# A change to a kernel

A Trainium2 kernel in raw Bass. Each change is traced through the code before it is run; then its result is given, and at the end why.

## The inputs

From the reference program:

~~~python
kernel_name = 'mk_decoder_postln_d4_seqx_r4_c4b520'
~~~

The reference program's inputs, by name, type and shape:

~~~text
x: float32 [8, 256, 256]
ctx_1024: float32 [8, 77, 256]
L0_attn_qkv_w: float32 [256, 768]
L0_attn_qkv_b: float32 [768]
L0_attn_w1_write: float32 [256, 64]
L0_attn_w2_write: float32 [256, 64]
L0_attn_w1_read: float32 [256, 64]
L0_attn_w2_read: float32 [256, 64]
L0_attn_kv_geo_w: float32 [256, 512]
L0_attn_out_w: float32 [256, 256]
L0_attn_out_b: float32 [256]
L0_attn_kv_gate: float32 []
L0_attn_mem_scale: float32 [16]
L0_attn_decay_logits: float32 [16]
L0_xattn_ln1_w: float32 [256]
L0_xattn_ln1_b: float32 [256]
L0_xattn_ln2_w: float32 [256]
L0_xattn_ln2_b: float32 [256]
L0_xattn_Wq: float32 [256, 1024]
L0_xattn_Wkv: float32 [256, 2048]
L0_xattn_Wo: float32 [1024, 256]
L0_ffn_router_w: float32 [256, 8]
L0_ffn_w1: float32 [8, 256, 256]
L0_ffn_w2: float32 [8, 256, 256]
L0_ffn_shared_gate_up: float32 [256, 512]
L0_ffn_shared_down: float32 [256, 256]
L0_ffn_shared_gate_w: float32 [256, 1]
L1_attn_Wq: float32 [256, 256]
L1_attn_bq: float32 [256]
L1_attn_Wk: float32 [256, 256]
L1_attn_bk: float32 [256]
L1_attn_Wv: float32 [256, 256]
L1_attn_bv: float32 [256]
L1_xattn_ln1_g: float32 [256]
L1_xattn_ln1_b: float32 [256]
L1_xattn_ln2_g: float32 [256]
L1_xattn_ln2_b: float32 [256]
L1_xattn_Wq: float32 [256, 1024]
L1_xattn_Wkv: float32 [256, 2048]
L1_xattn_Wo: float32 [1024, 256]
L1_ffn_expert_sel: float32 [16, 256]
L1_ffn_keys: float32 [16, 256, 64]
L1_ffn_values: float32 [16, 64, 256]
L1_ffn_route_scale: float32 [1]
L2_attn_Wq_w: float32 [256, 256]
L2_attn_Wq_b: float32 [256]
L2_attn_Wk_w: float32 [256, 256]
L2_attn_Wk_b: float32 [256]
L2_attn_Wv_w: float32 [256, 256]
L2_attn_Wv_b: float32 [256]
L2_attn_Wo_w: float32 [256, 256]
L2_attn_Wo_b: float32 [256]
L2_xattn_Wq: float32 [256, 256]
L2_xattn_bq: float32 [256]
L2_xattn_Wk: float32 [256, 256]
L2_xattn_bk: float32 [256]
L2_xattn_Wv: float32 [256, 256]
L2_xattn_bv: float32 [256]
L2_xattn_Wp: float32 [256, 256]
L2_xattn_bp: float32 [256]
L2_ffn_rhs: float32 [256, 256]
L3_attn_W_in: float32 [1024, 256]
L3_attn_b_in: float32 [1024]
L3_attn_W_gate: float32 [512, 256]
L3_attn_b_gate: float32 [512]
L3_attn_W_out: float32 [256, 512]
L3_attn_b_out: float32 [256]
L3_attn_A_log: float32 [512, 16]
L3_attn_B_mat: float32 [512, 16]
L3_attn_C_mat: float32 [512, 16]
L3_attn_D_vec: float32 [512]
L3_xattn_Wq: float32 [256, 256]
L3_xattn_bq: float32 [256]
L3_xattn_Wk: float32 [256, 256]
L3_xattn_bk: float32 [256]
L3_xattn_Wv: float32 [256, 256]
L3_xattn_bv: float32 [256]
L3_xattn_Wo: float32 [256, 256]
L3_xattn_bo: float32 [256]
L3_ffn_gate_w: float32 [256, 8]
L3_ffn_w1: float32 [8, 256, 1024]
L3_ffn_w2: float32 [8, 1024, 256]
~~~

## The kernel

This version passes the check below. Parts that the changes do not touch are left out, as marked.

~~~python
from contextlib import ExitStack
import numpy as np
import concourse.bass as bass
from concourse import mybir
F32 = mybir.dt.float32
BF16 = mybir.dt.bfloat16
I32 = mybir.dt.int32
U32 = mybir.dt.uint32
ALU = mybir.AluOpType
ACT = mybir.ActivationFunctionType
AX = mybir.AxisListType
P = 128
B = 8
T = 256
D = 256
C = D // P
TT = T // P
# ... lines 18 to 23 left out
EPS = 1e-5
MASKED = -1e30
BANK = 512
# ... lines 27 to 35 left out
CAP = 320
E3 = 8
F3 = 1024
ZERO_ROW = E3 * CAP
# ... lines 40 to 49 left out
CONST = columns([("ident", 128), ("causal", 128), ("causal_t", 128), ("block", 128), ("tri", 128), ("ones", 128),
# ... lines 51 to 73 left out
def part(image, table, name, chunks=None):
    at, n = table[name]
    v = image[:, at:at + n]
    return v.rearrange("p (c n) -> p c n", c=chunks) if chunks else v
def tail_dve(nc, S, dve, meanwhile=None):
    for tt in range(TT):
        nc.vector.bn_stats(S.bst[:, tt, :], S.ysb[:, tt, :])
    dve.drain()
    for tt in range(TT):
        last = nc.vector.bn_aggr(S.mv[:, tt, :], S.bst[:, tt, :])
    last.then_inc(S.ln_stat, 1)
    if meanwhile:
        meanwhile()
    dve.wait_ge(S.ln_rstd, 1)
    dve.sem_inc(S.ln_rstd, -1)
    dve.wait_ge(S.yn_free, 2)
    dve.sem_inc(S.yn_free, -2)
    for tt in range(TT):
        last = nc.vector.tensor_scalar(S.yn[:, tt, :], S.ysb[:, tt, :], S.mv[:, tt, 0:1], S.rstd[:, tt:tt + 1],
                                       ALU.subtract, ALU.mult)
    last.then_inc(S.yn_ready_pe, 1)
    dve.drain().then_inc(S.yn_ready_pool, 1)
def pool_rstd(nc, S, pool):
    pool.wait_ge(S.ln_stat, 1)
    pool.sem_inc(S.ln_stat, -1)
    nc.gpsimd.tensor_scalar(S.rstd[:], S.mv[:, :, 1], EPS, None, ALU.add)
    pool.drain()
    nc.gpsimd.tensor_tensor(S.rstd[:], S.rstd[:], part(S.const, CONST, "neg_half")[:, 0:TT], ALU.pow)\
        .then_inc(S.ln_rstd, 1)
# ... lines 103 to 111 left out
        for tt in range(TT):
# ... lines 113 to 121 left out
def pool_residual(nc, S, pool, b, bias=None):
# ... lines 123 to 128 left out
        for tt in range(TT):
            last = nc.gpsimd.tensor_tensor(S.xres[:, tt, :], S.x_nat[:, bass.ds(b * TT + tt, 1), :].rearrange("p a d -> p (a d)"), bias, ALU.add)
        last.then_inc(S.xres_ready, 1)
def dve_output(nc, S, dve, slot, meanwhile=None):
# ... lines 133 to 140 left out
def sync_x(nc, S, sp, b):
    sp.wait_ge(S.xc_free, 1)
    sp.sem_inc(S.xc_free, -1)
    sp.dma_start(S.xc[:, :, 1:1 + T], S.x_t[:, :, bass.ds(b * T, T)]).then_inc(S.xc_ready, 16)
# ... lines 145 to 198 left out
def attention16(nc, S, k, scale, mask=None, cross=False, out=True, geometry=False):
# ... lines 200 to 212 left out
    with ExitStack() as ctx:
        def sb(name, shape, dt=F32):
            return ctx.enter_context(nc.sbuf_tensor(f"{name}_{k}", shape, dt))
# ... lines 216 to 218 left out
        prob = sb("prob", [P, 2, HU * T])
# ... lines 220 to 251 left out
        def _(pe):
# ... lines 253 to 282 left out
            def transposes(u, half):
                qt, g = units[u]
                if u == 0 and half == 0:
                    pe.wait_ge(S.t_free[0], 1)
                    pe.sem_inc(S.t_free[0], -1)
                    pe.wait_ge(S.t_free[1], 1)
                    pe.sem_inc(S.t_free[1], -1)
                if u >= NU - 2 and half == 0:
                    pe.sem_inc(S.r_free[u % 2], 1)
                n = len(key_range(qt)) * kn
                for i in range(len(key_range(qt))):
                    for t in range(2 * half, 2 * half + 2):
                        last = nc.tensor.transpose(S.T[0:kn, half, (2 * i + t % 2) * P:(2 * i + t % 2 + 1) * P],
                                                   prob[:, u % 2, t * n + i * kn:t * n + (i + 1) * kn], S.ident)
                return last
# ... lines 298 to 333 left out
            def coordinates(tt):
# ... lines 335 to 339 left out
                before = S.xc[:, :, tt * P:(tt + 1) * P]
# ... lines 341 to 462 left out
        def _(act):
            act.wait_ge(S.weights_ready[k], 16)
            def exps(u):
                n = len(key_range(units[u][0])) * kn
                for t in range(HU):
                    last = nc.scalar.activation(prob[:, u % 2, t * n:(t + 1) * n], S.R[:, u % 2, t * n:(t + 1) * n], ACT.Exp,
                                                bias=neg_max[:, u % 2, t:t + 1])
# ... lines 470 to 516 left out
            def keys():
# ... lines 518 to 520 left out
                for h in range(HT):
                    nc.scalar.activation(k_own[:, 1, h, :], S.R[:, 1, BANK:BANK + key_tiles * kn], ACT.Identity,
                                         bias=bk_own[:, h:h + 1], scale=part(S.const, CONST, "head")[:, h:h + 1])
# ... lines 524 to 560 left out
        def _(dve):
# ... lines 562 to 623 left out
            def naturals():
# ... lines 625 to 637 left out
                flat = line[:].rearrange("p t w h i -> p (t w) (h i)")
# ... lines 639 to 658 left out
            def gates():
# ... lines 660 to 686 left out
                for a in range(2):
                    for tt in range(TT):
                        gate = mem[:, tt, :].unsqueeze(2).to_broadcast([P, H, DH16])
# ... lines 690 to 735 left out
        def _(pool):
            pool.wait_ge(S.weights_ready[k], 16)
            def roots():
                if geometry:
                    pool.wait_ge(S.norm_sum, 1)
                    pool.sem_inc(S.norm_sum, -1)
                    flat = norm2[:].rearrange("p t w h -> p (t w h)")
                    nc.gpsimd.tensor_tensor(flat, flat, part(S.const, CONST, "half"), ALU.pow).then_inc(S.norm_root, 1)
            bias = part(W, TB, "bo") if out else None
# ... lines 745 to 753 left out
def perceiver(nc, S, k):
# ... lines 755 to 763 left out
    with ExitStack() as ctx:
        def sb(name, shape, dt=F32):
            return ctx.enter_context(nc.sbuf_tensor(f"{name}_{k}", shape, dt))
# ... lines 767 to 776 left out
        prob = sb("prob", [P, 2, 2, XK])
# ... lines 778 to 813 left out
            def transposes(u, i):
                if u == 0 and i == 0:
                    pe.wait_ge(S.t_free[0], 1)
                    pe.sem_inc(S.t_free[0], -1)
                    pe.wait_ge(S.t_free[1], 1)
                    pe.sem_inc(S.t_free[1], -1)
                if u >= NU - 2 and i == 0:
                    pe.sem_inc(S.r_free[u % 2], 1)
                for c, n, first in KC:
                    last = nc.tensor.transpose(S.T[0:n, i, c * P:(c + 1) * P], prob[:, u % 2, i, first:first + n], S.ident)
                return last
# ... lines 825 to 930 left out
        def _(act):
# ... lines 932 to 939 left out
            def exps(u):
                for i in range(2):
                    last = nc.scalar.activation(prob[:, u % 2, i, :], S.R[:, u % 2, i * BANK:i * BANK + XK], ACT.Exp,
                                                bias=neg_max[:, u % 2, i:i + 1])
# ... lines 944 to 1081 left out
            nc.gpsimd.tensor_tensor(crs[:], crs[:], part(S.const, CONST, "neg_half")[:, 0:len(LC)], ALU.pow).then_inc(S.ctx_rstd, 1)
# ... lines 1083 to 1087 left out
def dve_top(nc, S, dve, gate, prob, top, index, index_f, pick, n, experts):
    for tt in range(TT):
        nc.vector.max(top[:, tt, :], prob[:, tt, :])
    dve.drain()
    for tt in range(TT):
# ... lines 1093 to 1096 left out
    iota = part(S.const, CONST, "iota")[:, 0:experts]
    for tt in range(TT):
# ... lines 1099 to 1103 left out
def moe_silu(nc, S, k):
    W, TB = S.arena[k % 2], PACK[k]
    E, FC = 8, 2
    with ExitStack() as ctx:
        def sb(name, shape, dt=F32):
            return ctx.enter_context(nc.sbuf_tensor(f"{name}_{k}", shape, dt))
        prob = sb("prob", [P, TT, E])
        logit = sb("logit", [P, TT, E + 1])
        nmax = sb("nmax", [P, TT])
        total = sb("total", [P, TT])
        shared_gate = sb("shared_gate", [P, TT])
        top = sb("top", [P, TT, 8])
        index = sb("index", [P, TT, 8], U32)
        index_f = sb("index_f", [P, TT, 8])
        pick = sb("pick", [P, TT, 2, E])
        gate = sb("gate", [P, TT, E])
        hid = sb("hid", [P, 2, FC * T])
# ... lines 1121 to 1129 left out
        def _(pe):
            w1 = part(W, TB, "w1", E * C)
            w2 = part(W, TB, "w2", E * FC)
# ... lines 1133 to 1183 left out
        def _(act):
            act.wait_ge(S.weights_ready[k], 16)
            with act.Fori(0, B) as b:
                act.wait_ge(S.max_ready, 1)
                act.sem_inc(S.max_ready, -1)
                for tt in range(TT):
                    nc.scalar.activation(prob[:, tt, :], logit[:, tt, 0:E], ACT.Exp, bias=nmax[:, tt:tt + 1],
                                         accum_out=total[:, tt:tt + 1])
# ... lines 1192 to 1209 left out
        def _(dve):
            with dve.Fori(0, B) as b:
# ... lines 1212 to 1229 left out
                def add(slot, scale):
# ... lines 1231 to 1258 left out
def moe_relu(nc, S, k):
    W, TB = S.arena[k % 2], PACK[k]
    E, EH, CHOSEN = 16, 64, 4
    HC = E * EH // P
    with ExitStack() as ctx:
        def sb(name, shape, dt=F32):
            return ctx.enter_context(nc.sbuf_tensor(f"{name}_{k}", shape, dt))
        prob = sb("prob", [P, TT, E])
        top = sb("top", [P, TT, 8])
        index = sb("index", [P, TT, 8], U32)
        index_f = sb("index_f", [P, TT, 8])
        pick = sb("pick", [P, TT, CHOSEN, E])
        gate = sb("gate", [P, TT, E])
        total = sb("total", [P, TT])
        hid = sb("hid", [P, TT, E * EH])
# ... lines 1274 to 1383 left out
def int8_product(nc, S, k):
    W, TB = S.arena[k % 2], PACK[k]
    with ExitStack() as ctx:
        def sb(name, shape, dt=F32):
            return ctx.enter_context(nc.sbuf_tensor(f"{name}_{k}", shape, dt))
# ... lines 1389 to 1491 left out
def selective_scan(nc, S, k):
    W, TB = S.arena[k % 2], PACK[k]
# ... lines 1494 to 1497 left out
    with ExitStack() as ctx:
        def sb(name, shape, dt=F32):
            return ctx.enter_context(nc.sbuf_tensor(f"{name}_{k}", shape, dt))
# ... lines 1501 to 1609 left out
        def _(dve):
            for s in range(2):
                nc.vector.memset(decay[:, s, :].rearrange("p (b t) -> p b t", b=B)[:, :, 0:1], 0.0).then_inc(S.decay_free, 1)
            with dve.Fori(0, CT) as ct:
# ... lines 1614 to 1617 left out
                for n in range(NS):
# ... lines 1619 to 1622 left out
                    nc.vector.tensor_tensor_scan(state[:, n % 2, :], decay[:, n % 2, :], u[:], 0.0, ALU.mult, ALU.add)\
# ... lines 1624 to 1630 left out
                nc.vector.scalar_tensor_tensor(xp[:], xp[:], part(w, SCAN, "d"), S.R[:].rearrange("p s n -> p (s n)"),
                                               ALU.mult, ALU.add).then_inc(S.r_free[0], 1)
                dve.drain()
                tile = gated[:, bass.ds(ct, 1), :].rearrange("p a n -> p (a n)")
# ... lines 1635 to 1637 left out
            with dve.Fori(0, B) as b:
                dve.wait_ge(S.y_full, 1)
                dve.sem_inc(S.y_full, -1)
                dve.sem_inc(S.xc_free, 1)
                dve.wait_ge(S.xres_ready, 1)
                dve.sem_inc(S.xres_ready, -1)
                nc.vector.tensor_tensor(S.ysb[:], S.O[:, 0, :].rearrange("p (t d) -> p t d", t=TT), S.xres[:], ALU.add)\
                    .then_inc(S.o_free[0], 1)
                dve.drain().then_inc(S.xres_free, 1)
                tail_dve(nc, S, dve)
        @block.gpsimd
        def _(pool):
            pool.sem_inc(S.state_used, 2)
            pool.sem_inc(S.scan_w_free, 1)
            with pool.Fori(0, CT) as ct:
                pool.wait_ge(S.scan_w_pool, 1)
                pool.sem_inc(S.scan_w_pool, -1)
                nc.gpsimd.tensor_tensor(bc[:], part(w, SCAN, "b"), part(w, SCAN, "c0"), ALU.mult)
                pool.drain()
                for n in range(NS):
                    last = nc.gpsimd.tensor_scalar(diag[:, n, :], S.ident, bc[:, n:n + 1], None, ALU.mult)
                last.then_inc(S.diag_ready, 1)
            pool.wait_ge(S.weights_ready[k], 16)
            with pool.Fori(0, B) as b:
                pool_residual(nc, S, pool, b, part(W, TB, "bo"))
                tail_pool(nc, S, pool, b)
# ... lines 1664 to 1693 stand in the diff
        xe = sb("xe", [P, 2, 3, D])
# ... lines 1695 to 1701 stand in the diff
            def weights(e, s):
                sp.dma_start(w1[:, s, :, :], S.w1_dram[bass.ds(e * P, P), :].rearrange("p (c f) -> p c f", c=C)).then_inc(S.ew_ready[s], 16)
                sp.dma_start(w2[:, s, :, :], S.w2_dram[bass.ds(e * P, P), :].rearrange("p (c f) -> p c f", c=FC)).then_inc(S.ew_ready[s], 16)
            def rows(e, s):
                sp.wait_ge(S.xe_free[s], 1)
                sp.sem_inc(S.xe_free[s], -1)
                sp.dma_start(xe[:, s, 0:2, :], S.xe_dram[bass.ds(e * CAP, 2 * P), :].rearrange("(t p) d -> p t d", p=P)).then_inc(S.xe_ready[s], 16)
                sp.dma_start(xe[0:CAP - 2 * P, s, 2, :], S.xe_dram[bass.ds(e * CAP + 2 * P, CAP - 2 * P), :]).then_inc(S.xe_ready[s], 16)
            sp.wait_ge(S.zeros_ready, 1)
            sp.sem_inc(S.zeros_ready, -1)
# ... lines 1712 to 1910 stand in the diff
                        dve.sem_inc(S.h_full_up, -1)
                        nc.vector.tensor_scalar(hid[:, 2 * j:2 * j + 2, :], S.R[:, 1, :].rearrange("p (i n) -> p i n", i=2)[:, :, 0:CAP],
                                                0.0, None, ALU.max).then_inc(S.r_free[1], 1)
                    dve.wait_ge(S.y_full, 1)
                    dve.sem_inc(S.y_full, -1)
                    dve.wait_ge(S.ye_free, 1)
                    dve.sem_inc(S.ye_free, -1)
# ... lines 1918 to 1967 stand in the diff
    with ExitStack() as ctx:
        S = Shared()
        def sb(name, shape, dt=F32):
            return ctx.enter_context(nc.sbuf_tensor(name, shape, dt))
        def sem(name):
            return ctx.enter_context(nc.semaphore(name))
        def sems(name, n=2):
            return [sem(f"{name}{i}") for i in range(n)]
        S.s_full = sem("s_full")
        S.max_ready = sem("max_ready")
        S.p_ready = sem("p_ready")
        S.t_full = sem("t_full")
        S.t_full_act = sem("t_full_act")
        S.pt_ready = sem("pt_ready")
        S.o_full = sem("o_full")
        S.q_full = sem("q_full")
# ... lines 1984 to 1989 stand in the diff
        S.at_full = sem("at_full")
        S.yt_full = sem("yt_full")
        S.ln_stat = sem("ln_stat")
        S.ln_rstd = sem("ln_rstd")
        S.yn_ready_pe = sem("yn_ready_pe")
        S.yn_ready_pool = sem("yn_ready_pool")
        S.yn_free = sem("yn_free")
        S.xres_ready = sem("xres_ready")
        S.xres_free = sem("xres_free")
        S.xc_ready = sem("xc_ready")
        S.xc_free = sem("xc_free")
        S.setup_act = sem("setup_act")
        S.setup_dve = sem("setup_dve")
        S.lines_full = sem("lines_full")
        S.nat_full = sem("nat_full")
        S.line_ready = sem("line_ready")
        S.lt_full = sem("lt_full")
        S.inc_full = sem("inc_full")
        S.k_nat_ready = sem("k_nat_ready")
        S.lr_full = sem("lr_full")
        S.lines_sb = sem("lines_sb")
        S.nat_geo = sem("nat_geo")
        S.inc_free = sem("inc_free")
        S.inc_ready = sem("inc_ready")
        S.mem_ready = sem("mem_ready")
        S.gate_exp = sem("gate_exp")
        S.norm_sum = sem("norm_sum")
        S.norm_root = sem("norm_root")
        S.ctx_ready = sem("ctx_ready")
        S.ctx_stat = sem("ctx_stat")
        S.ctx_rstd = sem("ctx_rstd")
        S.ctx_norm_ready = sem("ctx_norm_ready")
        S.ctx_nt_ready = sem("ctx_nt_ready")
        S.lat_ready = sem("lat_ready")
        S.lat_t_ready = sem("lat_t_ready")
        S.k_sb = sem("k_sb")
        S.hid_free = sem("hid_free")
        S.h_ready = sem("h_ready")
        S.sg_ready = sem("sg_ready")
        S.sh_ready = sem("sh_ready")
        S.scan_w = sem("scan_w")
        S.scan_w_pe = sem("scan_w_pe")
        S.scan_w_act = sem("scan_w_act")
        S.scan_w_pool = sem("scan_w_pool")
        S.scan_w_free = sem("scan_w_free")
        S.diag_ready = sem("diag_ready")
        S.state_ready = sem("state_ready")
        S.state_used = sem("state_used")
        S.xp_ready = sem("xp_ready")
        S.decay_ready = sem("decay_ready")
        S.decay_free = sem("decay_free")
        S.zeros_ready = sem("zeros_ready")
        S.slots_clear = sem("slots_clear")
        S.to_ready = sem("to_ready")
        S.to_free = sem("to_free")
        S.scattered = sem("scattered")
        S.dispatched = sem("dispatched")
        S.combined = sem("combined")
        S.gathered = sem("gathered")
        S.ye_free = sem("ye_free")
        S.ye_ready = sem("ye_ready")
        S.out_stored = sem("out_stored")
        S.r_free = sems("r_free")
        S.t_free = sems("t_free")
        S.o_free = sems("o_free")
        S.ew_ready = sems("ew_ready")
        S.ew_free = sems("ew_free")
        S.xe_ready = sems("xe_ready")
        S.xe_free = sems("xe_free")
        S.ye_stored = sems("ye_stored")
        S.weights_ready = sems("weights_ready", len(PACK))
        loaded = ctx.enter_context(nc.semaphore("loaded"))
        set_up = ctx.enter_context(nc.semaphore("set_up"))
        S.x_nat = sb("x_nat", [P, B * TT, D])
        S.x_t = sb("x_t", [P, C, N])
        S.ctx_t = sb("ctx_t", [P, C, B * CTX])
        S.const = sb("const", [P, sum(n for _, n in CONST.values())])
        S.masks = sb("masks", [P, 2, P], BF16)
        ident_b = sb("ident_b", [P, P], BF16)
        S.arena = [sb(f"arena{i}", [P, W_COLS]) for i in range(2)]
        S.xc = sb("xc", [P, C, 1 + T])
        S.xres = sb("xres", [P, TT, D])
        S.ysb = sb("ysb", [P, TT, D])
        S.yn = sb("yn", [P, TT, D])
        S.bst = sb("bst", [P, TT, 6])
        S.mv = sb("mv", [P, TT, 2])
        S.rstd = sb("rstd", [P, TT])
        S.ident = part(S.const, CONST, "ident")
        S.ident_b = ident_b[:]
        S.R = ctx.enter_context(nc.psum_tensor("R", [P, 2, 2 * BANK], F32))
        S.T = ctx.enter_context(nc.psum_tensor("T", [P, 2, BANK], F32))
        S.O = ctx.enter_context(nc.psum_tensor("O", [P, 2, BANK], F32))
        S.packs = [dram[f"pack{i}"] for i in range(len(PACK))]
        S.ctx_dram, S.scan_dram, S.w1_dram, S.w2_dram = dram["ctx"], dram["scan"], dram["w1"], dram["w2"]
        S.xe_dram = nc.dram_tensor("slots_in", (E3 * CAP + N, D), F32, kind="Internal").ap()
        S.ye_dram = nc.dram_tensor("slots_out", (E3 * CAP + 1, D), F32, kind="Internal").ap()
        with nc.Block() as block:
            @block.sync
            def _(sp):
                sp.dma_start(S.const[:], dram["const"]).then_inc(loaded, 16)
                sp.dma_start(S.x_t[:], dram["x_t"].rearrange("(c p) n -> p c n", p=P)).then_inc(loaded, 16)
                sp.dma_start(S.x_nat[:], dram["x"].rearrange("(t p) d -> p t d", p=P)).then_inc(loaded, 16)
# ... lines 2092 to 2096 left out
                sp.sem_inc(S.xc_free, 1)
                sp.sem_inc(S.xres_free, 1)
                sp.sem_inc(S.yn_free, 2)
                sp.wait_ge(loaded, 64)
            @block.vector
            def _(dve):
                nc.vector.memset(S.xc[:], 0.0).then_inc(set_up, 1)
                dve.wait_ge(loaded, 64)
                nc.vector.tensor_copy(S.masks[:, 0, :], part(S.const, CONST, "causal"))
# ... lines 2106 to 2130 left out
def pack_inputs(i):
# ... lines 2132 to 2188 left out
    const = cat(np.eye(P), np.where(j <= p, 0, MASKED), np.where(p <= j, 0, MASKED), np.where(p // 64 == j // 64, 0, MASKED),
# ... lines 2190 to 2207 left out
~~~

## The check

Each version is built for the chip and then run in the instruction-level simulator with its race detector on. The run must end, and the outputs must be finite and agree with the reference within bounds. A version can fail by a data race, a semaphore race, a deadlock, NaN or inf, wrong values, a read of memory that it has not written, or a refusal by the build. The simulator fills memory that was never written with NaN and refuses most reads of bytes that still belong to an earlier tile. The race detector takes semaphore waits and drains, with what follows from them, as order. Queue order serves between TensorE's matmuls and transposes, except in the row-tile case below; on another engine it does not order a compute instruction's write after an earlier compute instruction's read, whatever the distance. It also counts as data races, when nothing orders them, two engines on one PSUM bank and 32-partition quadrant, reads included; two matmuls from different row tiles of one tiling mode into one bank and quadrant; and two Pool instructions in which different Q7 cores both read or both write the same 16 partitions, the cores being counted from each operand's start partition. A wait on an engine's compute instruction covers its earlier compute instructions. Most reads of SBUF or PSUM bytes last written under another tensor's name are refused, padding included.

## Change 1, to the kernel above

~~~diff
--- before.py
+++ after.py
@@ -1664,30 +1664,36 @@
 def moe_capacity(nc, S, k, out):
     W, TB = S.arena[k % 2], PACK[k]
     FC = F3 // P
+    NT = B * TT
+    GROUPS = 4
+    GT = NT // GROUPS
     ROWS = [(0, P), (1, P), (2, CAP - 2 * P)]
+    ge = S.arena[(k + 1) % 2][:, 0:NT * D].rearrange("p (t d) -> p t d", t=NT)
+    y = S.arena[(k + 1) % 2][:, NT * D:2 * NT * D].rearrange("p (t d) -> p t d", t=NT)
     with ExitStack() as ctx:
         def sb(name, shape, dt=F32):
             return ctx.enter_context(nc.sbuf_tensor(f"{name}_{k}", shape, dt))
-        logit = sb("logit", [P, TT, E3])
-        nmax = sb("nmax", [P, TT])
-        total = sb("total", [P, TT])
-        prob = sb("prob", [P, TT, E3])
-        top = sb("top", [P, TT, 8])
-        index = sb("index", [P, TT, 8], U32)
-        index_f = sb("index_f", [P, TT, 8])
-        one_hot = sb("one_hot", [P, TT, E3])
-        before = sb("before", [P, TT + 1, E3])
-        ranks = sb("ranks", [P, TT, E3])
-        pos = sb("pos", [P, TT])
-        kept = sb("kept", [P, TT])
-        slot_f = sb("slot_f", [P, TT])
-        spare = sb("spare", [P, TT])
-        to_f = sb("to_f", [P, TT])
-        to = sb("to", [P, TT], U32)
-        back = sb("back", [P, B, TT], U32)
-        gates = sb("gates", [P, B, TT])
-        back_b = sb("back_b", [P, TT], U32)
-        gate_b = sb("gate_b", [P, TT])
+        prob = sb("prob", [P, NT, E3])
+        total = sb("total", [P, NT])
+        top = sb("top", [P, NT, 8])
+        index = sb("index", [P, NT, 8], U32)
+        index_f = sb("index_f", [P, NT, 8])
+        one_hot = sb("one_hot", [P, NT, E3])
+        count = sb("count", [P, E3, NT])
+        until = sb("until", [P, E3, NT])
+        carry = sb("carry", [P, E3, NT])
+        ranks = sb("ranks", [P, NT, E3])
+        pos = sb("pos", [P, NT])
+        kept = sb("kept", [P, NT])
+        slot_f = sb("slot_f", [P, NT])
+        spare = sb("spare", [P, NT])
+        to_f = sb("to_f", [P, NT])
+        to = sb("to", [P, NT], U32)
+        back = sb("back", [P, NT], U32)
+        gates = sb("gates", [P, NT])
+        bst = sb("bst", [P, NT, 6])
+        mv = sb("mv", [P, NT, 2])
+        rstd = sb("rstd", [P, NT])
         zeros = sb("zeros", [P, 5 * D])
         w1 = sb("w1", [P, 2, C, F3])
         w2 = sb("w2", [P, 2, FC, D])
@@ -1695,7 +1701,6 @@
         xe_t = sb("xe_t", [P, C, CAP])
         hid = sb("hid", [P, FC, CAP])
         ye = sb("ye", [P, 2, 3, D])
-        ge = sb("ge", [P, TT, D])
         block = ctx.enter_context(nc.Block())
         @block.sync
         def _(sp):
@@ -1712,199 +1717,207 @@
             for i in range(E3 * CAP // (5 * P)):
                 sp.dma_start(S.xe_dram[i * 5 * P:(i + 1) * 5 * P, :].rearrange("(p r) d -> p (r d)", p=P), zeros[:]).then_inc(S.slots_clear, 16)
             sp.dma_start(S.ye_dram[ZERO_ROW:ZERO_ROW + 1, :], zeros[0:1, 0:D]).then_inc(S.slots_clear, 16)
-            with sp.Fori(0, B) as b:
-                sync_x(nc, S, sp, b)
-            sp.wait_ge(S.xc_free, 1)
             for s in range(2):
                 weights(s, s)
             sp.wait_ge(S.dispatched, 1)
             sp.sem_inc(S.dispatched, -1)
+            for s in range(2):
+                rows(s, s)
             with sp.Fori(0, E3 // 2 - 1) as pair:
                 e = pair * 2
                 for s in range(2):
-                    rows(e + s, s)
-                for s in range(2):
+                    rows(e + (2 + s), s)
                     sp.wait_ge(S.ew_free[s], 1)
                     sp.sem_inc(S.ew_free[s], -1)
                     weights(e + (2 + s), s)
-            for s in range(2):
-                rows(E3 - 2 + s, s)
-            with sp.Fori(0, B) as b:
+            with sp.Fori(0, GROUPS) as g:
                 sp.wait_ge(S.yn_ready_pe, 1)
                 sp.sem_inc(S.yn_ready_pe, -1)
-                sp.dma_start(out[bass.ds(b * T, T), :].rearrange("(t p) d -> p t d", p=P), S.yn[:]).then_inc(S.out_stored, 16)
-                sp.wait_ge(S.out_stored, 16)
-                sp.sem_inc(S.out_stored, -16)
-                sp.sem_inc(S.yn_free, 1)
+                sp.dma_start(out[bass.ds(g * (GT * P), GT * P), :].rearrange("(t p) d -> p t d", p=P), y[:, bass.ds(g * GT, GT), :])\
+                    .then_inc(S.out_stored, 16)
+            sp.wait_ge(S.out_stored, 16 * GROUPS)
         @block.tensor
         def _(pe):
             gate = part(W, TB, "gate", C)
             tri, ones = part(S.const, CONST, "tri"), part(S.const, CONST, "ones")
             pe.wait_ge(S.weights_ready[k], 16)
-            with pe.Fori(0, B) as b:
-                pe.wait_ge(S.xc_ready, 16)
-                pe.sem_inc(S.xc_ready, -16)
+            pe.wait_ge(S.o_free[0], 1)
+            pe.sem_inc(S.o_free[0], -1)
+            for tt in range(NT):
+                for c in range(C):
+                    last = nc.tensor.matmul(S.O[:, 0, tt * E3:(tt + 1) * E3], S.x_t[:, c, tt * P:(tt + 1) * P], gate[:, c, :],
+                                            start=(c == 0), stop=(c == C - 1))
+            last.then_inc(S.q_full, 1)
+            pe.wait_ge(S.h_ready, 1)
+            pe.sem_inc(S.h_ready, -1)
+            pe.wait_ge(S.o_free[1], 1)
+            pe.sem_inc(S.o_free[1], -1)
+            pe.wait_ge(S.o_free[0], 1)
+            pe.sem_inc(S.o_free[0], -1)
+            flat = one_hot[:].rearrange("p t e -> p (t e)")
+            nc.tensor.matmul(S.O[:, 0, 0:NT * E3], ones, flat, start=True, stop=True)
+            nc.tensor.matmul(S.O[:, 1, 0:NT * E3], tri, flat, start=True, stop=True).then_inc(S.v_full, 1)
+            def transposes(s):
+                pe.wait_ge(S.xe_ready[s], 32)
+                pe.sem_inc(S.xe_ready[s], -32)
+                for c in range(C):
+                    pe.wait_ge(S.t_free[c], 1)
+                    pe.sem_inc(S.t_free[c], -1)
+                    for t, n in ROWS:
+                        last = nc.tensor.transpose(S.T[:, c, t * P:t * P + n], xe[0:n, s, t, c * P:(c + 1) * P], S.ident[0:n, 0:n])
+                    last.then_inc(S.at_full, 1)
+            def expert(s, last_one=False):
+                pe.wait_ge(S.t_free[0], 1)
+                pe.sem_inc(S.t_free[0], -1)
+                pe.wait_ge(S.t_free[1], 1)
+                pe.sem_inc(S.t_free[1], -1)
+                pe.sem_inc(S.t_free[0], 1)
+                pe.sem_inc(S.t_free[1], 1)
+                pe.wait_ge(S.ew_ready[s], 32)
+                pe.sem_inc(S.ew_ready[s], -32)
+                for j in range(FC // 2):
+                    pe.wait_ge(S.r_free[j % 2], 1)
+                    pe.sem_inc(S.r_free[j % 2], -1)
+                    for i in range(2):
+                        for c in range(C):
+                            last = nc.tensor.matmul(S.R[:, j % 2, i * BANK:i * BANK + CAP], w1[:, s, c, (2 * j + i) * P:(2 * j + i + 1) * P],
+                                                    xe_t[:, c, :], start=(c == 0), stop=(c == C - 1))
+                    last.then_inc(S.h_full if j % 2 == 0 else S.h_full_up, 1)
+                if not last_one:
+                    transposes(1 - s)
+                pe.wait_ge(S.r_free[0], 1)
+                pe.sem_inc(S.r_free[0], -1)
+                pe.wait_ge(S.r_free[1], 1)
+                pe.sem_inc(S.r_free[1], -1)
+                pe.sem_inc(S.r_free[0], 1)
+                pe.sem_inc(S.r_free[1], 1)
                 pe.wait_ge(S.o_free[0], 1)
                 pe.sem_inc(S.o_free[0], -1)
-                for tt in range(TT):
-                    for c in range(C):
-                        last = nc.tensor.matmul(S.O[:, 0, tt * E3:(tt + 1) * E3], S.xc[:, c, 1 + tt * P:1 + (tt + 1) * P], gate[:, c, :],
-                                                start=(c == 0), stop=(c == C - 1))
-                last.then_inc(S.q_full, 1)
-                pe.wait_ge(S.h_ready, 1)
-                pe.sem_inc(S.h_ready, -1)
                 pe.wait_ge(S.o_free[1], 1)
                 pe.sem_inc(S.o_free[1], -1)
-                for tt in range(TT):
-                    nc.tensor.matmul(S.O[:, 1, tt * E3:(tt + 1) * E3], tri, one_hot[:, tt, :], start=True, stop=False)
-                    last = nc.tensor.matmul(S.O[:, 1, tt * E3:(tt + 1) * E3], ones, before[:, tt, :], start=False, stop=True)
-                last.then_inc(S.v_full, 1)
-            with pe.Fori(0, E3 // 2) as pair:
-                for s in range(2):
-                    pe.wait_ge(S.xe_ready[s], 32)
-                    pe.sem_inc(S.xe_ready[s], -32)
-                    for c in range(C):
-                        pe.wait_ge(S.t_free[c], 1)
-                        pe.sem_inc(S.t_free[c], -1)
-                        for t, n in ROWS:
-                            last = nc.tensor.transpose(S.T[:, c, t * P:t * P + n], xe[0:n, s, t, c * P:(c + 1) * P], S.ident[0:n, 0:n])
-                        last.then_inc(S.at_full, 1)
-                    pe.wait_ge(S.t_free[0], 1)
-                    pe.sem_inc(S.t_free[0], -1)
-                    pe.wait_ge(S.t_free[1], 1)
-                    pe.sem_inc(S.t_free[1], -1)
-                    pe.sem_inc(S.t_free[0], 1)
-                    pe.sem_inc(S.t_free[1], 1)
-                    pe.wait_ge(S.ew_ready[s], 32)
-                    pe.sem_inc(S.ew_ready[s], -32)
-                    for j in range(FC // 2):
-                        pe.wait_ge(S.r_free[j % 2], 1)
-                        pe.sem_inc(S.r_free[j % 2], -1)
-                        for i in range(2):
-                            for c in range(C):
-                                last = nc.tensor.matmul(S.R[:, j % 2, i * BANK:i * BANK + CAP], w1[:, s, c, (2 * j + i) * P:(2 * j + i + 1) * P],
-                                                        xe_t[:, c, :], start=(c == 0), stop=(c == C - 1))
-                        last.then_inc(S.h_full if j % 2 == 0 else S.h_full_up, 1)
-                    pe.wait_ge(S.r_free[0], 1)
-                    pe.sem_inc(S.r_free[0], -1)
-                    pe.wait_ge(S.r_free[1], 1)
-                    pe.sem_inc(S.r_free[1], -1)
-                    pe.sem_inc(S.r_free[0], 1)
-                    pe.sem_inc(S.r_free[1], 1)
-                    pe.wait_ge(S.o_free[0], 1)
-                    pe.sem_inc(S.o_free[0], -1)
-                    pe.wait_ge(S.o_free[1], 1)
-                    pe.sem_inc(S.o_free[1], -1)
-                    for t, n in ROWS:
-                        for f in range(FC):
-                            last = nc.tensor.matmul(S.O[0:n, t // 2, (t % 2) * D:(t % 2 + 1) * D], hid[:, f, t * P:t * P + n], w2[:, s, f, :],
-                                                    start=(f == 0), stop=(f == FC - 1))
-                        if t == 1:
-                            last.then_inc(S.y_full, 1)
-                    last.then_inc(S.v_full, 1)
+                for t, n in ROWS:
+                    for f in range(FC):
+                        last = nc.tensor.matmul(S.O[0:n, t // 2, (t % 2) * D:(t % 2 + 1) * D], hid[:, f, t * P:t * P + n], w2[:, s, f, :],
+                                                start=(f == 0), stop=(f == FC - 1))
+                    if t == 1:
+                        last.then_inc(S.y_full, 1)
+                last.then_inc(S.v_full_act, 1)
+            transposes(0)
+            with pe.Fori(0, E3 // 2 - 1):
+                expert(0)
+                expert(1)
+            expert(0)
+            expert(1, last_one=True)
         @block.scalar
         def _(act):
-            with act.Fori(0, B) as b:
-                act.wait_ge(S.max_ready, 1)
-                act.sem_inc(S.max_ready, -1)
-                for tt in range(TT):
-                    nc.scalar.activation(prob[:, tt, :], logit[:, tt, :], ACT.Exp, bias=nmax[:, tt:tt + 1],
-                                         accum_out=total[:, tt:tt + 1])
-                act.drain().then_inc(S.p_ready, 1)
-            with act.Fori(0, E3 // 2) as pair:
-                e = pair * 2
-                for s in range(2):
-                    for c in range(C):
-                        act.wait_ge(S.at_full, 1)
-                        act.sem_inc(S.at_full, -1)
-                        nc.scalar.activation(xe_t[:, c, :], S.T[:, c, 0:CAP], ACT.Copy).then_inc(S.t_free[c], 1)
-                    act.sem_inc(S.xe_free[s], 1)
-                    for j in range(0, FC // 2, 2):
-                        act.wait_ge(S.h_full, 1)
-                        act.sem_inc(S.h_full, -1)
-                        nc.scalar.activation(hid[:, 2 * j:2 * j + 2, :], S.R[:, 0, :].rearrange("p (i n) -> p i n", i=2)[:, :, 0:CAP],
-                                             ACT.Relu).then_inc(S.r_free[0], 1)
-                    act.wait_ge(S.v_full, 1)
-                    act.sem_inc(S.v_full, -1)
-                    act.wait_ge(S.ye_stored[s], 32)
-                    act.sem_inc(S.ye_stored[s], -32)
-                    act.sem_inc(S.ye_free, 1)
-                    n = ROWS[2][1]
-                    nc.scalar.activation(ye[0:n, s, 2, :], S.O[0:n, 1, 0:D], ACT.Copy).then_inc(S.o_free[1], 1)
-                    act.drain()
-                    act.dma_start(S.ye_dram[bass.ds((e + s) * CAP + 2 * P, n), :], ye[0:n, s, 2, :]).then_inc(S.ye_stored[s], 16)
-                    act.wait_ge(S.ye_ready, 1)
-                    act.sem_inc(S.ye_ready, -1)
-                    act.dma_start(S.ye_dram[bass.ds((e + s) * CAP, 2 * P), :].rearrange("(t p) d -> p t d", p=P), ye[:, s, 0:2, :])\
-                        .then_inc(S.ye_stored[s], 16)
+            act.wait_ge(S.max_ready, 1)
+            act.sem_inc(S.max_ready, -1)
+            nc.scalar.activation(prob[:], prob[:], ACT.Exp).then_inc(S.p_ready, 1)
+            def transposes(s):
+                for c in range(C):
+                    act.wait_ge(S.at_full, 1)
+                    act.sem_inc(S.at_full, -1)
+                    nc.scalar.activation(xe_t[:, c, :], S.T[:, c, 0:CAP], ACT.Copy).then_inc(S.t_free[c], 1)
+                act.sem_inc(S.xe_free[s], 1)
+            def expert(e, s, last_one=False):
+                for j in range(0, FC // 2, 2):
+                    act.wait_ge(S.h_full, 1)
+                    act.sem_inc(S.h_full, -1)
+                    nc.scalar.activation(hid[:, 2 * j:2 * j + 2, :], S.R[:, 0, :].rearrange("p (i n) -> p i n", i=2)[:, :, 0:CAP],
+                                         ACT.Relu).then_inc(S.r_free[0], 1)
+                if not last_one:
+                    transposes(1 - s)
+                act.wait_ge(S.v_full_act, 1)
+                act.sem_inc(S.v_full_act, -1)
+                act.wait_ge(S.ye_stored[s], 32)
+                act.sem_inc(S.ye_stored[s], -32)
+                act.sem_inc(S.ye_free, 1)
+                n = ROWS[2][1]
+                nc.scalar.activation(ye[0:n, s, 2, :], S.O[0:n, 1, 0:D], ACT.Copy).then_inc(S.o_free[1], 1)
+                act.drain()
+                act.dma_start(S.ye_dram[bass.ds(e * CAP + 2 * P, n), :], ye[0:n, s, 2, :]).then_inc(S.ye_stored[s], 16)
+                act.wait_ge(S.ye_ready, 1)
+                act.sem_inc(S.ye_ready, -1)
+                act.dma_start(S.ye_dram[bass.ds(e * CAP, 2 * P), :].rearrange("(t p) d -> p t d", p=P), ye[:, s, 0:2, :])\
+                    .then_inc(S.ye_stored[s], 16)
+            transposes(0)
+            with act.Fori(0, E3 // 2 - 1) as pair:
+                expert(pair * 2, 0)
+                expert(pair * 2 + 1, 1)
+            expert(E3 - 2, 0)
+            expert(E3 - 1, 1, last_one=True)
             for s in range(2):
                 act.wait_ge(S.ye_stored[s], 32)
                 act.sem_inc(S.ye_stored[s], -32)
             act.sem_inc(S.combined, 1)
         @block.vector
         def _(dve):
-            nc.vector.memset(before[:], 0.0)
-            nc.vector.tensor_scalar(spare[:, 0:1], part(S.const, CONST, "row"), float(ZERO_ROW), None, ALU.add)
-            nc.vector.tensor_scalar(spare[:, 1:2], part(S.const, CONST, "row"), float(ZERO_ROW + P), None, ALU.add)
+            iota = part(S.const, CONST, "iota")
+            nc.vector.memset(carry[:], 1.0)
+            nc.vector.tensor_scalar(spare[:], iota, float(P), float(ZERO_ROW), ALU.mult, ALU.add)
             dve.drain()
-            with dve.Fori(0, B) as b:
-                dve.wait_ge(S.q_full, 1)
-                dve.sem_inc(S.q_full, -1)
-                dve.sem_inc(S.xc_free, 1)
-                nc.vector.tensor_copy(logit[:].rearrange("p t e -> p (t e)"), S.O[:, 0, 0:TT * E3]).then_inc(S.o_free[0], 1)
-                dve.drain()
-                nc.vector.tensor_reduce(nmax[:], logit[:], AX.X, ALU.max, negate=True).then_inc(S.max_ready, 1)
-                dve.wait_ge(S.p_ready, 1)
-                dve.sem_inc(S.p_ready, -1)
-                nc.vector.reciprocal(total[:], total[:])
-                dve.drain()
-                for tt in range(TT):
-                    nc.vector.tensor_scalar(prob[:, tt, :], prob[:, tt, :], total[:, tt:tt + 1], None, ALU.mult)
-                dve.drain()
-                for tt in range(TT):
-                    nc.vector.max(top[:, tt, :], prob[:, tt, :])
-                dve.drain()
-                for tt in range(TT):
-                    nc.vector.max_index(index[:, tt, :], top[:, tt, :], prob[:, tt, :])
-                dve.drain()
-                nc.vector.tensor_copy(index_f[:], index[:])
-                nc.vector.tensor_copy(before[:, 0, :], before[:, TT, :])
-                dve.drain()
-                for tt in range(TT):
-                    nc.vector.tensor_scalar(one_hot[:, tt, :], part(S.const, CONST, "iota")[:, 0:E3], index_f[:, tt, 0:1], None, ALU.is_equal)
-                    dve.drain()
-                    last = nc.vector.tensor_tensor(before[:, tt + 1, :], before[:, tt, :], one_hot[:, tt, :], ALU.add)
-                    dve.drain()
-                dve.drain().then_inc(S.h_ready, 1)
-                dve.wait_ge(S.v_full, 1)
-                dve.sem_inc(S.v_full, -1)
-                nc.vector.tensor_tensor(ranks[:].rearrange("p t e -> p (t e)"), S.O[:, 1, 0:TT * E3],
-                                        one_hot[:].rearrange("p t e -> p (t e)"), ALU.mult).then_inc(S.o_free[1], 1)
-                dve.drain()
-                nc.vector.tensor_reduce(pos[:], ranks[:], AX.X, ALU.add)
-                dve.drain()
-                nc.vector.tensor_scalar(pos[:], pos[:], 1.0, None, ALU.subtract)
-                dve.drain()
-                nc.vector.tensor_scalar(kept[:], pos[:], float(CAP), None, ALU.is_lt)
-                nc.vector.scalar_tensor_tensor(slot_f[:], index_f[:, :, 0], float(CAP), pos[:], ALU.mult, ALU.add)
-                dve.drain()
-                nc.vector.tensor_tensor(gates[:, bass.ds(b, 1), :].rearrange("p a t -> p (a t)"), top[:, :, 0], kept[:], ALU.mult)
-                nc.vector.tensor_tensor(to_f[:], slot_f[:], spare[:], ALU.subtract)
-                nc.vector.tensor_scalar(pos[:], slot_f[:], float(ZERO_ROW), None, ALU.subtract)
-                dve.drain()
-                nc.vector.tensor_tensor(to_f[:], to_f[:], kept[:], ALU.mult)
-                nc.vector.tensor_tensor(pos[:], pos[:], kept[:], ALU.mult)
-                dve.drain()
-                nc.vector.tensor_tensor(to_f[:], to_f[:], spare[:], ALU.add)
-                nc.vector.tensor_scalar(pos[:], pos[:], float(ZERO_ROW), None, ALU.add)
-                dve.drain()
-                dve.wait_ge(S.to_free, 1)
-                dve.sem_inc(S.to_free, -1)
-                nc.vector.tensor_copy(back[:, bass.ds(b, 1), :].rearrange("p a t -> p (a t)"), pos[:])
-                nc.vector.tensor_copy(to[:], to_f[:])
-                nc.vector.tensor_scalar(spare[:], spare[:], float(T), None, ALU.add)
-                dve.drain().then_inc(S.to_ready, 1)
-            with dve.Fori(0, E3 // 2) as pair:
+            nc.vector.memset(carry[:, :, 0:1], 0.0)
+            nc.vector.tensor_scalar(spare[:], spare[:], part(S.const, CONST, "row"), None, ALU.add)
+            dve.wait_ge(S.q_full, 1)
+            dve.sem_inc(S.q_full, -1)
+            logits = S.O[:, 0, 0:NT * E3].rearrange("p (t e) -> p t e", t=NT)
+            nc.vector.tensor_reduce(total[:], logits, AX.X, ALU.max)
+            dve.drain()
+            nc.vector.tensor_tensor(prob[:], logits, total[:].unsqueeze(2).to_broadcast([P, NT, E3]), ALU.subtract).then_inc(S.o_free[0], 1)
+            dve.drain().then_inc(S.max_ready, 1)
+            dve.wait_ge(S.p_ready, 1)
+            dve.sem_inc(S.p_ready, -1)
+            nc.vector.tensor_reduce(total[:], prob[:], AX.X, ALU.add)
+            dve.drain()
+            nc.vector.reciprocal(total[:], total[:])
+            dve.drain()
+            nc.vector.tensor_tensor(prob[:], prob[:], total[:].unsqueeze(2).to_broadcast([P, NT, E3]), ALU.mult)
+            dve.drain()
+            for tt in range(NT):
+                nc.vector.max(top[:, tt, :], prob[:, tt, :])
+            dve.drain()
+            for tt in range(NT):
+                nc.vector.max_index(index[:, tt, :], top[:, tt, :], prob[:, tt, :])
+            dve.drain()
+            nc.vector.tensor_copy(index_f[:], index[:])
+            dve.drain()
+            nc.vector.tensor_tensor(one_hot[:], iota[:, 0:E3].unsqueeze(1).to_broadcast([P, NT, E3]),
+                                    index_f[:, :, 0:1].to_broadcast([P, NT, E3]), ALU.is_equal).then_inc(S.h_ready, 1)
+            dve.wait_ge(S.v_full, 1)
+            dve.sem_inc(S.v_full, -1)
+            nc.vector.tensor_copy(count[:], S.O[:, 0, 0:NT * E3].rearrange("p (t e) -> p e t", t=NT)).then_inc(S.o_free[0], 1)
+            dve.drain()
+            nc.vector.tensor_tensor_scan(until[:].rearrange("p e t -> p (e t)"), carry[:].rearrange("p e t -> p (e t)"),
+                                         count[:].rearrange("p e t -> p (e t)"), 0.0, ALU.mult, ALU.add)
+            dve.drain()
+            nc.vector.tensor_tensor(until[:], until[:], count[:], ALU.subtract)
+            dve.drain()
+            nc.vector.tensor_tensor(ranks[:], S.O[:, 1, 0:NT * E3].rearrange("p (t e) -> p t e", t=NT),
+                                    until[:].rearrange("p e t -> p t e"), ALU.add).then_inc(S.o_free[1], 1)
+            dve.drain()
+            nc.vector.tensor_tensor(ranks[:], ranks[:], one_hot[:], ALU.mult)
+            dve.drain()
+            nc.vector.tensor_reduce(pos[:], ranks[:], AX.X, ALU.add)
+            dve.drain()
+            nc.vector.tensor_scalar(pos[:], pos[:], 1.0, None, ALU.subtract)
+            dve.drain()
+            nc.vector.tensor_scalar(kept[:], pos[:], float(CAP), None, ALU.is_lt)
+            nc.vector.scalar_tensor_tensor(slot_f[:], index_f[:, :, 0], float(CAP), pos[:], ALU.mult, ALU.add)
+            dve.drain()
+            nc.vector.tensor_tensor(gates[:], top[:, :, 0], kept[:], ALU.mult)
+            nc.vector.tensor_tensor(to_f[:], slot_f[:], spare[:], ALU.subtract)
+            nc.vector.tensor_scalar(pos[:], slot_f[:], float(ZERO_ROW), None, ALU.subtract)
+            dve.drain()
+            nc.vector.tensor_tensor(to_f[:], to_f[:], kept[:], ALU.mult)
+            nc.vector.tensor_tensor(pos[:], pos[:], kept[:], ALU.mult)
+            dve.drain()
+            nc.vector.tensor_tensor(to_f[:], to_f[:], spare[:], ALU.add)
+            nc.vector.tensor_scalar(pos[:], pos[:], float(ZERO_ROW), None, ALU.add)
+            dve.drain()
+            nc.vector.tensor_copy(to[:], to_f[:])
+            nc.vector.tensor_copy(back[:], pos[:])
+            dve.drain().then_inc(S.to_ready, 1)
+            with dve.Fori(0, E3 // 2):
                 for s in range(2):
                     for j in range(1, FC // 2, 2):
                         dve.wait_ge(S.h_full_up, 1)
@@ -1918,50 +1931,47 @@
                     dve.sem_inc(S.ew_free[s], 1)
                     nc.vector.tensor_copy(ye[:, s, 0:2, :], S.O[:, 0, :].rearrange("p (t d) -> p t d", t=TT)).then_inc(S.o_free[0], 1)
                     dve.drain().then_inc(S.ye_ready, 1)
-            with dve.Fori(0, B) as b:
-                dve.wait_ge(S.gathered, (b + 1) * (16 * TT))
-                dve.wait_ge(S.xres_ready, 1)
-                dve.sem_inc(S.xres_ready, -1)
-                for tt in range(TT):
-                    nc.vector.scalar_tensor_tensor(S.ysb[:, tt, :], ge[:, tt, :], gate_b[:, tt:tt + 1], S.xres[:, tt, :], ALU.mult, ALU.add)
-                dve.drain().then_inc(S.xres_free, 1)
-                tail_dve(nc, S, dve)
+            for g in range(GROUPS):
+                dve.wait_ge(S.gathered, 16 * GT * (g + 1))
+                for tt in range(g * GT, (g + 1) * GT):
+                    nc.vector.scalar_tensor_tensor(y[:, tt, :], ge[:, tt, :], gates[:, tt:tt + 1], S.x_nat[:, tt, :], ALU.mult, ALU.add)
+                dve.drain()
+                for tt in range(g * GT, (g + 1) * GT):
+                    nc.vector.bn_stats(bst[:, tt, :], y[:, tt, :])
+            dve.drain()
+            for tt in range(NT):
+                last = nc.vector.bn_aggr(mv[:, tt, :], bst[:, tt, :])
+            last.then_inc(S.ln_stat, 1)
+            dve.wait_ge(S.ln_rstd, 1)
+            dve.sem_inc(S.ln_rstd, -1)
+            for tt in range(NT):
+                last = nc.vector.tensor_scalar(y[:, tt, :], y[:, tt, :], mv[:, tt, 0:1], rstd[:, tt:tt + 1], ALU.subtract, ALU.mult)
+                if (tt + 1) % GT == 0:
+                    last.then_inc(S.yn_ready_pe, 1)
         @block.gpsimd
         def _(pool):
             nc.gpsimd.memset(zeros[:], 0.0).then_inc(S.zeros_ready, 1)
-            pool.sem_inc(S.to_free, 1)
             for s in range(2):
                 pool.sem_inc(S.ye_stored[s], 32)
                 pool.sem_inc(S.xe_free[s], 1)
             pool.wait_ge(S.slots_clear, 16 * (E3 * CAP // (5 * P) + 1))
-            pool.sem_inc(S.slots_clear, -(16 * (E3 * CAP // (5 * P) + 1)))
-            with pool.Fori(0, B) as b:
-                nc.gpsimd.tensor_copy(S.xres[:], S.x_nat[:, bass.ds(b * TT, TT), :])
-                pool.wait_ge(S.to_ready, 1)
-                pool.sem_inc(S.to_ready, -1)
-                pool.drain()
-                for tt in range(TT):
-                    nc.gpsimd.indirect_dma_start(S.xe_dram[:, :], bass.IndirectOffsetOnAxis(ap=to[:, tt:tt + 1], axis=0),
-                                                 S.xres[:, tt, :], None).then_inc(S.scattered, 16)
-                pool.wait_ge(S.scattered, (b + 1) * (16 * TT))
-                pool.sem_inc(S.to_free, 1)
+            pool.wait_ge(S.to_ready, 1)
+            pool.sem_inc(S.to_ready, -1)
+            for tt in range(NT):
+                nc.gpsimd.indirect_dma_start(S.xe_dram[:, :], bass.IndirectOffsetOnAxis(ap=to[:, tt:tt + 1], axis=0),
+                                             S.x_nat[:, tt, :], None).then_inc(S.scattered, 16)
+            pool.wait_ge(S.scattered, 16 * NT)
             pool.sem_inc(S.dispatched, 1)
             pool.wait_ge(S.combined, 1)
             pool.sem_inc(S.combined, -1)
-            with pool.Fori(0, B) as b:
-                pool.wait_ge(S.xres_free, 1)
-                pool.sem_inc(S.xres_free, -1)
-                nc.gpsimd.tensor_copy(back_b[:], back[:, bass.ds(b, 1), :].rearrange("p a t -> p (a t)"))
-                nc.gpsimd.tensor_copy(gate_b[:], gates[:, bass.ds(b, 1), :].rearrange("p a t -> p (a t)"))
-                pool.drain()
-                for tt in range(TT):
-                    nc.gpsimd.indirect_dma_start(ge[:, tt, :], None, S.ye_dram[:, :],
-                                                 bass.IndirectOffsetOnAxis(ap=back_b[:, tt:tt + 1], axis=0)).then_inc(S.gathered, 16)
-                nc.gpsimd.tensor_copy(S.xres[:], S.x_nat[:, bass.ds(b * TT, TT), :]).then_inc(S.xres_ready, 1)
-                pool_rstd(nc, S, pool)
-                pool.wait_ge(S.yn_ready_pool, 1)
-                pool.sem_inc(S.yn_ready_pool, -1)
-                pool.sem_inc(S.yn_free, 1)
+            for tt in range(NT):
+                nc.gpsimd.indirect_dma_start(ge[:, tt, :], None, S.ye_dram[:, :],
+                                             bass.IndirectOffsetOnAxis(ap=back[:, tt:tt + 1], axis=0)).then_inc(S.gathered, 16)
+            pool.wait_ge(S.ln_stat, 1)
+            pool.sem_inc(S.ln_stat, -1)
+            nc.gpsimd.tensor_scalar(rstd[:], mv[:, :, 1], EPS, None, ALU.add)
+            pool.drain()
+            nc.gpsimd.tensor_tensor(rstd[:], rstd[:], part(S.const, CONST, "neg_half"), ALU.pow).then_inc(S.ln_rstd, 1)
 class Shared:
     pass
 def decoder(nc, dram, layers=range(12)):
@@ -1984,6 +1994,7 @@
         S.k_full = sem("k_full")
         S.k_full_act = sem("k_full_act")
         S.v_full = sem("v_full")
+        S.v_full_act = sem("v_full_act")
         S.h_full = sem("h_full")
         S.h_full_up = sem("h_full_up")
         S.y_full = sem("y_full")
~~~

### Trace

1. Hunks in order.
 - Header: NT=16, GROUPS=4, GT=4. `ge` and `y` become views of `S.arena[(k + 1) % 2]`, columns 0:4096 and 4096:8192. Router tiles grow to 16 token tiles; `count`, `until`, `carry`, `bst`, `mv`, `rstd` are new.
 - sync: no `sync_x`; two `rows` issued ahead of the pair loop; output stored in four groups, one wait for 64.
 - tensor: logits in one pass from `S.x_t` into O bank 0; `ones` product into bank 0 and `tri` product into bank 1; next expert's transposes hoisted inside `expert`.
 - scalar: one Exp; hoisted copies; `v_full_act` replaces `v_full`.
 - vector: batched softmax, a scan for ranks, a grouped tail on `gathered`.
 - gpsimd: 16 scatters with one wait, 16 gathers with no wait, one rstd.
 - Shared: new semaphore `v_full_act`.

2. Arena size. The views need 8192 columns. `W_COLS` is in omitted lines. In `moe_silu`, `w1` has E*C=16 chunks and `w2` has E*FC=16; with FC*P=256 hidden columns and D=256 these are 4096+4096, before gate and shared weights. That supports a width above 8192. `moe_capacity` takes `out` and its sync block shows no load of a next pack, so no weight DMA competes. Both views are written under the arena's name (gathers, then `scalar_tensor_tensor(y...)`) before being read.

3. Constants. `spare` is [P,16] and reads whole `iota`; `moe_relu` has E=16 experts and `dve_top` slices `iota` to `experts`, so at least 16 columns exist. `rstd` [P,16] reads whole `neg_half`. Its width is in omitted lines; the slices `0:TT` and `0:len(LC)` show only that it is not always used whole. No failure can be drawn from it. Tile growth is about nine times 512 bytes less the old 64-byte tiles and the 2 KiB `ge`: a few KiB, and the total cannot be formed.

4. Router PSUM. PE takes `o_free[0]` and writes tt=0 at columns 0:8, tt=7 at 56:64, tt=15 at 120:128. Each group closes before the next start; by the Trainium skill's PSUM page a start clears the bank's bits, not its data, so finished columns survive. DVE reads after `q_full`; its subtract increments `o_free[0]`, which also covers the earlier reduce. PE then waits `h_ready`, `o_free[1]`, `o_free[0]` before both products. `count` releases bank 0 and the `ranks` add releases bank 1. Each VectorE instruction has only one PSUM tensor. Closed.

5. Rank arithmetic. `ones` gives each tile's count, rearranged to [e,t]. `carry` is 1 except 0 at t=0, so the scan restarts for each expert; subtracting `count` gives counts of earlier tiles. For counts 3,5,2 the scan is 3,8,10 and the exclusive value 0,3,8. Adding the inclusive `tri` rank and subtracting 1 gives the old position. `spare` is 2560+128*tt+p: tt=0,p=0 is 2560, tt=15,p=127 is 4607, the last row of 2560+2048. Both `carry` memsets are split by a drain, and further drains precede the scan. `prob`, `total` and `pos` have drains between reads and rewrites. Closed.

6. Softmax hand-off. The drain increments `max_ready`, ScalarE exponentiates in place, and `p_ready` is waited before DVE's sum. Scatter offsets in `to` stand behind `to_ready`. Sixteen scatters name distinct rows, and the wait is for 16*16=256, the whole sum; then `dispatched`. Clears are awaited at 16*(4+1)=80. Closed.

7. Does the hoisted transpose deadlock? Before the loop, rows 0 and 1 are issued, using the initial `xe_free` credits. PE transposes slot 0, runs expert 0's first layer, then transposes slot 1, which is already loaded. ScalarE finishes j=0 and j=2 relus, then copies slot 1: the same order. Sync issues rows 2 after ScalarE's slot 0 release, waits `ew_free[0]`, loads weights 2, issues rows 3, and so on; pair=2 issues rows 6 and 7. Expert 1's hoist needs rows 2, issued without needing expert 1 finished. The last expert omits the hoist on both engines. No cycle.

8. Is `xe_t` overwritten while read? `at_full` is attached to transposes issued after all first-layer matmuls, and PE completes them in program order, so ScalarE's copy follows the reads. The next expert waits both `t_free`. `hid` for the next expert is written only after that expert's `h_full` or `h_full_up`, later in PE order than the second-layer reads. DVE's `ew_free` follows `ye_free`, which ScalarE raises after `v_full_act`, after the last read of `w2`. Closed.

9. The gathers. Pool runs, for tt in 0..15, `indirect_dma_start(ge[:, tt, :], ...).then_inc(S.gathered, 16)` with no wait between them. DVE runs `dve.wait_ge(S.gathered, 16 * GT * (g + 1))`: 64, 128, 192, 256. Can 64 be met without gathers 0..3 complete? All sixteen can be in flight, with a sum of 256 available. Gathers 0..2 may contribute 48, gather 3 may have 15 of 16, and gather 4 a first +1: 48+15+1=64 with part of `ge[:, 3, :]` missing. The Trainium skill's page "DMA: Bandwidth & Descriptors" describes exactly this for DMAs in flight sharing one semaphore, and says queue placement does not order DMA completion. If increments arrive as whole 16s, four later gathers may still satisfy the wait.

10. Did the old form close that? It waited `(b + 1) * (16 * TT)`, but Pool issued the next pair only after `xres_free`, raised by DVE after that wait. Only one batch was outstanding, so each threshold was the full sum. The removed `xres_free` wait was that protection. In the new form only g=3, at 256, is sound; g=0, 1 and 2 can be met by different increments. The `ge` reads of those groups are consequently unordered with their gather writes.

11. Tail. Groups write separate `y` tiles; a drain lies between `y` and `bn_stats`, another before `bn_aggr`. The in-place normalise follows `ln_rstd`. PE-named `yn_ready_pe` gets four increments from one engine, and each output DMA follows its own. `out_stored` is waited at 64, the full sum. Closed.

12. Weighing. The arena aliasing looked riskiest but closes as far as printed lines go; the width of `neg_half` remains unseen. The definite fault is `gathered`: partial thresholds over sixteen unordered DMAs, met at g=0. It is first a wait that different increments can satisfy, with the data race on `ge` as its consequence. The forecast is a semaphore race; the remaining doubt is whether the detector takes gathers of one Pool queue as ordered.

Verdict before the run: it fails with a semaphore race (chance of passing: 17 in 100).

### Result

The version failed with a semaphore race.

~~~text
SemaphoreRace: DVE (I-11392) waits for semaphore $173 gathered >= 64, which can be met by Pool (I-11530) (incremented it to 16), Pool (I-11533) (incremented it to 32), Pool (I-11536) (incremented it to 48), Pool (I-11539) (incremented it to 64) and also by Pool (I-11566) (incremented it to 208), Pool (I-11569) (incremented it to 224), Pool (I-11572) (incremented it to 240), Pool (I-11575) (incremented it to 256): on hardware the wait may pass after either.
~~~

## Trying a fix

Step 9 found this. In the message, DVE's first wait, `gathered >= 64`, is met by the first four Pool gathers (16 to 64) or by the last four (208 to 256). Each group needs its own semaphore, whose 64 is the full sum.

~~~diff
--- before.py
+++ after.py
@@ -1933,5 +1933,5 @@
                     dve.drain().then_inc(S.ye_ready, 1)
             for g in range(GROUPS):
-                dve.wait_ge(S.gathered, 16 * GT * (g + 1))
+                dve.wait_ge(S.gathered[g], 16 * GT)
                 for tt in range(g * GT, (g + 1) * GT):
                     nc.vector.scalar_tensor_tensor(y[:, tt, :], ge[:, tt, :], gates[:, tt:tt + 1], S.x_nat[:, tt, :], ALU.mult, ALU.add)
@@ -1967,5 +1967,5 @@
             for tt in range(NT):
                 nc.gpsimd.indirect_dma_start(ge[:, tt, :], None, S.ye_dram[:, :],
-                                             bass.IndirectOffsetOnAxis(ap=back[:, tt:tt + 1], axis=0)).then_inc(S.gathered, 16)
+                                             bass.IndirectOffsetOnAxis(ap=back[:, tt:tt + 1], axis=0)).then_inc(S.gathered[tt // GT], 16)
             pool.wait_ge(S.ln_stat, 1)
             pool.sem_inc(S.ln_stat, -1)
@@ -2057,5 +2057,5 @@
         S.dispatched = sem("dispatched")
         S.combined = sem("combined")
-        S.gathered = sem("gathered")
+        S.gathered = sems("gathered", 4)
         S.ye_free = sem("ye_free")
         S.ye_ready = sem("ye_ready")
~~~

Gathers 0..3, 4..7, 8..11 and 12..15 now increment `gathered[0]` to `gathered[3]`. Each wait for 64 needs all four of its group, so no other gather can meet it and the reads of `ge` are ordered. `out_stored`, `scattered` and `slots_clear` already wait for full sums. Three semaphores are added; the printed lists likely leave room for them. The remaining doubt is a second fault hidden by this one, such as the arena views' earlier use. Chance of passing: 85 in 100.

The patched version passed the check.

The run confirms that the patched version passes the check, though it was not run on a chip. The patch cures the fault: each group's 64 is the whole sum on its own semaphore. It gives up no overlap, since all 16 gathers still go out without a wait and the tail still starts by group; the price is three more semaphores. The forecast's room for them rested partly on left-out lines; this build accepted it.

## Why change 1 failed

The deciding rule comes from the Trainium skill's page "DMA: Bandwidth & Descriptors": only the full sum of the DMAs in flight on one semaphore proves that their data landed.

Before the change, the thresholds were cumulative too. There Pool issued the next pair only after `xres_free` and the `ln_stat` wait in `pool_rstd`, both raised by DVE after its `gathered` wait.

The page reports stale data observed on trn2 when two DMAs in flight shared one semaphore, so the fault is real on a chip too.

The trace in hindsight. The forecast was right, and step 9 decided it; its partial sum 48+15+1=64 recounts correctly. Step 10 names `xres_free` as the old protection; the `ln_stat` wait in `pool_rstd` and the `yn_ready_pool` wait after it held the next pair back as well. Steps 2 and 3 rested on left-out lines, the arena width and the width of `neg_half`; the patched version keeps both uses and passes, which settles those doubts for the check. The last doubt, whether gathers of one Pool queue count as ordered, is settled by the message.

To carry over. When a change batches DMAs that used to be issued one group at a time, list everything in flight on each shared semaphore and check that every wait asks for the full sum. Intermediate thresholds need a semaphore per group, or the next group held back until the earlier group's count has been met.
